# A change to a kernel

A Trainium2 kernel in raw Bass. Each change is traced through the code before it is run; then its result is given, and at the end why.

## The inputs

From the reference program:

~~~python
kernel_name = 'mk_xattn_ffn_d2_seqx_r8_b74d92'
~~~

The reference program's inputs, by name, type and shape:

~~~text
x: float32 [8, 128, 128]
ctx_1024: float32 [8, 128, 128]
L0_xattn_Wq1: float32 [128, 512]
L0_xattn_Wk1: float32 [128, 512]
L0_xattn_Wv1: float32 [128, 512]
L0_xattn_Wq2: float32 [128, 512]
L0_xattn_Wk2: float32 [128, 512]
L0_xattn_Wv2: float32 [128, 512]
L0_xattn_alpha_attn: float32 []
L0_xattn_Wout: float32 [512, 128]
L0_xattn_bout: float32 [128]
L0_ffn_Wg: float32 [128, 8]
L0_ffn_We: float32 [128, 128]
L0_ffn_be: float32 [128]
L1_xattn_Wq: float32 [128, 512]
L1_xattn_Wk: float32 [128, 512]
L1_xattn_Wv: float32 [128, 512]
L1_xattn_Wo: float32 [512, 128]
L1_xattn_bo: float32 [128]
L1_ffn_router_w: float32 [8, 128]
L1_ffn_W1: float32 [8, 128, 512]
L1_ffn_b1: float32 [8, 512]
L1_ffn_W2: float32 [8, 512, 128]
L1_ffn_b2: float32 [8, 128]
~~~

## The kernel

This version passes the check below. Parts that the changes do not touch are left out, as marked.

~~~python
from contextlib import ExitStack
import concourse.bass as bass
from concourse import mybir
ALU = mybir.AluOpType
ACT = mybir.ActivationFunctionType
AX = mybir.AxisListType
F32 = mybir.dt.float32
BF16 = mybir.dt.bfloat16
I32 = mybir.dt.int32
U32 = mybir.dt.uint32
F16 = mybir.dt.float16
EPS = 1e-5
def two_layers(nc, x, ctx_1024, L0_xattn_Wq1, L0_xattn_Wk1, L0_xattn_Wv1, L0_xattn_Wq2, L0_xattn_Wk2,
               L0_xattn_Wv2, L0_xattn_alpha_attn, L0_xattn_Wout, L0_xattn_bout, L0_ffn_Wg, L0_ffn_We,
               L0_ffn_be, L1_xattn_Wq, L1_xattn_Wk, L1_xattn_Wv, L1_xattn_Wo, L1_xattn_bo,
               L1_ffn_router_w, L1_ffn_W1, L1_ffn_b1, L1_ffn_W2, L1_ffn_b2, out):
    NT, P, D = x.shape
    INNER = L0_xattn_Wq1.shape[1]
    DH = 64
    H = INNER // DH
    C = INNER // P
    E = L0_ffn_Wg.shape[1]
    FF = L1_ffn_W1.shape[2]
    FC = FF // P
    T = NT * P
    SCALE = float(DH) ** -0.5
    CAP0 = T // E
    CAP1 = -(-(T * 5) // (E * 4))
    REM = CAP1 - P
    GR = -(-(E - 1) * REM // P)
    ST = E - 1 + GR
    PER = P // REM
    FAR = 2048.0
    ROW = 2 * D
# ... lines 35 to 37 left out
    with ctx:
        def sb(name, shape, dt=F32):
            return ctx.enter_context(nc.sbuf_tensor(name, shape, dt))
        def sems(names):
            return [ctx.enter_context(nc.semaphore(n)) for n in names.split()]
        m0, m1, s_even, s_odd, t_even, t_odd, o_a, o_b = [
            ctx.enter_context(nc.psum_tensor(n, [P, 512], F32))
            for n in ("m0", "m1", "s_even", "s_odd", "t_even", "t_odd", "o_a", "o_b")]
        s_bank, t_bank = (s_even, s_odd), (t_even, t_odd)
        def chunks(bank):
            return bank[:, :].rearrange("p (c n) -> p c n", c=C)
        ident = sb("ident", [P, P])
        ones = sb("ones", [P, P], BF16)
        before = sb("before", [P, P], BF16)
# ... lines 52 to 120 left out
        pick_id = sb("pick_id", [P, NT, 2, E], F16)
        at_rank = sb("at_rank", [P, NT, CAP1], F16)
        g_idx = sb("g_idx", [P, ST], U32)
        s_idx = sb("s_idx", [P, ST], U32)
# ... lines 125 to 135 left out
        rows_dram = nc.dram_tensor("rows_dram", [T, ROW], F32, kind="Internal").ap()
# ... lines 137 to 155 left out
        def half(n, par):
            return 2 * n - 1 + par
        def both(n):
            return 2 * n
# ... lines 160 to 170 left out
        pick_id_s, at_rank_s, idx_mm, g_idx_s, s_idx_s, rows_stored = sems(
            "pick_id_s at_rank_s idx_mm g_idx_s s_idx_s rows_stored")
# ... lines 173 to 179 left out
        def before_d1(k, c, d2_s, dl_s):
            return (dl_s, k - 1) if c else (d2_s, k)
# ... lines 182 to 185 left out
        ORDER = [5, 6, 7, 1, 2, 3, 4]
        GATHER_FOR = [[4], [8], [5], [6], [0, 7], [1], [2], [3]]
        GATHERS = [j for js in GATHER_FOR for j in js]
        ROWS_OF = {1: [4], 2: [5], 3: [6, 8], 4: [0], 5: [1], 6: [2], 7: [7, 3]}
        ROWS = [j for e in range(1, E) for j in ROWS_OF[e]]
        def rows_used(j):
            return (E - 1 - PER) * REM if j == E else P
        def experts_of(j):
            e0 = PER * (j - (E - 1))
            return slice(e0, min(e0 + PER, E - 1))
# ... lines 196 to 221 left out
            def next_tile(n):
                sp.wait_ge(n_xn, n)
                sp.wait_ge(xb_s, n)
                sp.dma_start(x_in[:, :], x[bass.ds(n, 1)].rearrange("a p d -> (a p) d")).then_inc(x_in_s, 16)
                sp.wait_ge(n_mm, n)
                sp.dma_start(ctx_in[:, :], ctx_1024[bass.ds(n, 1)].rearrange("a p d -> (a p) d")).then_inc(ctx_in_s, 16)
                sp.dma_start(w1[:, bass.ds(n, 1), :].rearrange("p a f -> p (a f)"),
                             w1_d[:, bass.ds(n, 1), :].rearrange("p a f -> p (a f)")).then_inc(w1_in, 16)
                sp.dma_start(w2[:, bass.ds(n, 1), :, :].rearrange("p a c n -> p (a c) n"),
                             w2_d[:, bass.ds(n, 1), :, :].rearrange("p a c n -> p (a c) n")).then_inc(w2_in, 16)
# ... lines 232 to 252 left out
        def _(pool):
# ... lines 254 to 256 left out
            nc.gpsimd.memset(eps_col[:, :], EPS).then_inc(const_s, 1)
            pool.wait_ge(const_s, 4)
            nc.gpsimd.affine_select(out=ident[:, :], in_=ident[:, :], compare_op=ALU.not_equal, fill=1.0, base=0,
                                    pattern=[[-1, P]], channel_multiplier=1).then_inc(const_s, 1)
            def rstd(mv, r, mv_s, r_s, n):
                pool.wait_ge(mv_s, both(n))
                nc.gpsimd.tensor_tensor(r[:, 0:1], mv[:, 1:2], eps_col[:, :], ALU.add).then_inc(r_s, 1)
                pool.wait_ge(r_s, both(n) - 1)
                nc.gpsimd.tensor_tensor(r[:, 1:2], r[:, 0:1], minus_half[:, :], ALU.pow).then_inc(r_s, 1)
            def residual(k):
                pool.wait_ge(x_in_s, 16 * (k + 1))
                nc.gpsimd.tensor_tensor(xb[:, :], x_in[:, :], bout_b[:, :], ALU.add).then_inc(xb_s, 1)
            rstd(mv_n, rstd_n, n_mv, n_rstd, 1)
            pool.dma_start(alpha[:, 0:1], L0_xattn_alpha_attn.rearrange("(a b) -> a b", a=1).broadcast_to([P, 1])).then_inc(alpha_in, 16)
            nc.gpsimd.affine_select(out=before[:, :], in_=ones[:, :], compare_op=ALU.is_gt, fill=0.0, base=0,
                                    pattern=[[1, P]], channel_multiplier=-1).then_inc(const_s, 1)
            nc.gpsimd.memset(pick_sum[:, :], 0.0).then_inc(const_s, 1)
            for e in range(E):
                nc.gpsimd.memset(first_first[:, e:e + 1], float(E - e)).then_inc(const_s, 1)
            pool.wait_ge(bout_in, 16)
            residual(0)
            def count_choice(n):
                pool.wait_ge(loc_mm, n)
                nc.gpsimd.tensor_tensor(pick_sum[:, :], pick_sum[:, :], pick[:, :], ALU.add).then_inc(pick_sum_s, 1)
            def x2_and_bias(n, c):
                pool.wait_ge(x2_s, n)
                if c:
                    pool.wait_ge(x3_s, n - 1)
                nc.gpsimd.tensor_tensor(xb2[:, :], x2[:, :], bo_b[:, :], ALU.add).then_inc(xb2_s, 1)
            def move_vl(n, c):
                pool.wait_ge(vl_sb, n)
                if c:
                    pool.wait_ge(ob_mm, n - 1)
                nc.gpsimd.tensor_tensor(pool_carrier[:, :], eps_col[:, :], eps_col[:, :], ALU.add)
                nc.gpsimd.tensor_copy(vl[:, :, :], vl_next[:, :, :]).then_inc(vl_moved, 1)
            def step(k, b, c, nxt):
# ... lines 293 to 302 left out
                if b:
                    x2_and_bias(nB, c)
                if c:
                    pool.wait_ge(x3_s, nC)
                    nc.gpsimd.tensor_copy(rows_all[:, bass.ds(k - 2, 1), D:2 * D].rearrange("p a d -> p (a d)"),
                                          x3[:, :]).then_inc(x3_all_s, 1)
                    pool.wait_ge(c_h, nC)
                    nc.gpsimd.tensor_copy(rows_all[:, bass.ds(k - 2, 1), 0:D].rearrange("p a d -> p (a d)"),
                                          h_c[:, :]).then_inc(h_all_s, 1)
                    pool.wait_ge(ct_sb, nC)
                    nc.gpsimd.tensor_copy(ht_all[:, bass.ts(k - 2, P)], h_ct[:, :]).then_inc(ht_all_s, 1)
                rstd(mv_b, rstd_b, b_mv, b_rstd, nA)
                if nxt:
                    pool.wait_ge(x1_s, nA)
                    residual(k + 1)
            step(0, False, False, True)
            nc.gpsimd.iota(token[:, 0, :], [[P, NT]], base=0, channel_multiplier=1,
                           allow_small_or_imprecise_dtypes=True).then_inc(const_s, 1)
            nc.gpsimd.iota(token[:, 1, :], [[P, NT]], base=-int(FAR), channel_multiplier=1,
                           allow_small_or_imprecise_dtypes=True).then_inc(const_s, 1)
            nc.gpsimd.iota(ranks_of[:, :], [[1, CAP1]], base=0, channel_multiplier=0,
                           allow_small_or_imprecise_dtypes=True).then_inc(const_s, 1)
            nc.gpsimd.memset(minus_one[:, :], -1.0)
            nc.gpsimd.memset(pick_id[:, :, :, :], 0.0).then_inc(const_s, 1)
            pool.wait_ge(stage_b_in, 96)
            step(1, True, False, True)
            with pool.Fori(2, NT - 1) as k:
                step(k, True, True, True)
            step(NT - 1, True, True, False)
            rstd(mv_2, rstd_2, b2_mv, b2_rstd, NT)
            pool.wait_ge(b2_rstd, both(NT))
            nc.gpsimd.tensor_tensor(minus_r2[:, :], rstd_2[:, 1:2], minus_one[:, :], ALU.mult).then_inc(b2_rstd, 1)
            rstd(mv_c, rstd_c, c_mv, c_rstd, NT - 1)
            move_vl(NT, True)
            x2_and_bias(NT, True)
            pool.wait_ge(w2_in, 16 * (NT + 1))
            pool.wait_ge(x3_all_s, NT - 2)
            for t in range(4):
                nc.gpsimd.tensor_tensor(b20_x[:, t, :], rows_all[:, t, D:2 * D], b20_b[:, :], ALU.add).then_inc(b20_x_s, 1)
            rstd(mv_c, rstd_c, c_mv, c_rstd, NT)
            pool.wait_ge(x3_s, NT)
            for t in range(4, NT):
                nc.gpsimd.tensor_tensor(b20_x[:, t, :], rows_all[:, t, D:2 * D], b20_b[:, :], ALU.add).then_inc(b20_x_s, 1)
            pool.wait_ge(rows_stored, 16 * NT)
            pool.wait_ge(g_idx_s, 1)
            for j in GATHERS:
                nc.gpsimd.indirect_dma_start(
                    out=xg[:, j, :], out_offset=None,
                    in_=rows_dram, in_offset=bass.IndirectOffsetOnAxis(ap=g_idx[:, j:j + 1], axis=0),
                    bounds_check=T - 1, oob_is_err=False).then_inc(xg_in[j], 16)
            pool.wait_ge(acc_out, 32)
            pool.wait_ge(s_idx_s, 1)
            for i, j in enumerate(ROWS):
                w = rows_used(j)
                pool.wait_ge(yr_sb, i + 1)
                nc.gpsimd.indirect_dma_start(
                    out=out.rearrange("t p d -> (t p) d"),
                    out_offset=bass.IndirectOffsetOnAxis(ap=s_idx[0:w, j:j + 1], axis=0),
                    in_=y_rows[0:w, j, :], in_offset=None, bounds_check=T - 1, oob_is_err=False).then_inc(out_s, 16)
            pool.wait_ge(out_s, 16 * ST)
        @block.scalar
        def _(act):
            act.dma_start(ctx_in[:, :], ctx_1024[0]).then_inc(ctx_in_s, 16)
            act.dma_start(bout_b[:, :], L0_xattn_bout.rearrange("(a d) -> a d", a=1).broadcast_to([P, D])).then_inc(bout_in, 16)
            act.dma_start(rw_rows[:, :], L1_ffn_router_w).then_inc(small_in, 16)
            act.dma_start(b1_rows[:, :], L1_ffn_b1.rearrange("e (c p) -> (e c) p", p=P)).then_inc(small_in, 16)
            act.dma_start(b2_rows[:, :], L1_ffn_b2).then_inc(small_in, 16)
            def out_of_psum(dst, src, mm, done, n):
                act.wait_ge(mm, n)
                nc.scalar.copy(dst, src).then_inc(done, 1)
            def queries(dst, src, mm, done, n):
                act.wait_ge(mm, n)
                nc.scalar.activation(dst, src, ACT.Copy, scale=-SCALE).then_inc(done, 1)
            def exp_half(par, low_s, tmm_before, n_before, done, n, by=-1.0):
                act.wait_ge(low_s, half(n, par))
                if not (isinstance(n_before, int) and n_before == 0):
                    act.wait_ge(tmm_before, half(n_before, par))
                for c in range(C):
                    last = nc.scalar.activation(probs[:, par, c, :], chunks(s_bank[par])[:, c, :], ACT.Exp,
                                                bias=low[:, par, c:c + 1], scale=by, accum_out=wsum[:, par, c:c + 1])
                last.then_inc(done, 1)
            def turned(par, tmm, tsb, n):
                act.wait_ge(tmm, half(n, par))
                nc.scalar.copy(probs_t[:, par, :, :], chunks(t_bank[par])).then_inc(tsb[par], 1)
            def by_head(bank):
                return bank[:, :].rearrange("p (h d) -> p h d", h=H)
            def gate_exp(n):
                act.wait_ge(g_less, n)
                nc.scalar.activation(lg[:, 1, :], lg[:, 0, :], ACT.Exp, accum_out=gate[:, 1:2]).then_inc(g_exp, 1)
            def step(k, b, c, nxt):
                nA, nB, nC = k + 1, k, k - 1
                if c:
                    turned(0, dl_tmm, dl_tsb, nC)
                if b:
                    out_of_psum(h_bt[:, :], o_b[:, 0:P], bt_mm, bt_sb, nB)
                if b:
                    queries(q1[:, :, :], chunks(m1), q1_mm, q1_sb, nA)
                    out_of_psum(v1[:, :, :], by_head(m0), v1_mm, v1_sb, nA)
                exp_half(0, d1_low, *before_d1(k, c, d2_tmm, dl_tmm), d1_exp, nA)
                exp_half(1, d1_low, *before_d1(k, c, d2_tmm, dl_tmm), d1_exp, nA)
                if b:
                    gate_exp(nB)
                    act.wait_ge(vl_moved, nB)
                out_of_psum(vl_next[:, :, :], by_head(m0), vl_mm, vl_sb, nA)
                if c:
                    out_of_psum(att_bt[:, :, :], chunks(o_b), ob_mm, ob_sb, nC)
                exp_half(0, d2_low, d1_tmm, nA, d2_exp, nA)
                turned(0, d1_tmm, d1_tsb, nA)
                if b:
                    out_of_psum(h_2t[:, :], o_b[:, 3 * P:4 * P], b2t_mm, b2t_sb, nB)
                turned(1, d1_tmm, d1_tsb, nA)
                exp_half(1, d2_low, d1_tmm, nA, d2_exp, nA)
                if b:
                    queries(ql[:, :, :], chunks(m0), ql_mm, ql_sb, nB)
                if c:
                    out_of_psum(h_ct[:, :], o_b[:, 0:P], ct_mm, ct_sb, nC)
                turned(0, d2_tmm, d2_tsb, nA)
                turned(1, d2_tmm, d2_tsb, nA)
                if c:
                    out_of_psum(lg_all[:, bass.ds(k - 2, 1), :].rearrange("p a e -> p (a e)"), o_b[:, P:P + E], cl_mm, cl_s, nC)
                if b:
                    exp_half(0, dl_low, d2_tmm, nA, dl_exp, nB)
                out_of_psum(att_at[:, :, :], chunks(o_a), oa_mm, oa_sb, nA)
                if b:
                    exp_half(1, dl_low, d2_tmm, nA, dl_exp, nB)
            queries(q2[:, :, :], chunks(m0), q2_mm, q2_sb, 1)
            act.wait_ge(alpha_in, 16)
            nc.scalar.activation(alpha[:, 1:2], alpha[:, 0:1], ACT.Exp, scale=-1.0).then_inc(alpha_exp, 1)
            step(0, False, False, True)
            step(1, True, False, True)
            with act.Fori(2, NT - 1) as k:
                step(k, True, True, True)
            step(NT - 1, True, True, False)
            def hidden0(u):
                c, t0, t1, bank = HID0[u]
                w = (t1 - t0) * P
                at = c * P if bank is m1 and t0 == NT - 1 else 0
                act.wait_ge(hid0_mm, u + 1 if t0 < NT - 1 else len(HID0))
                nc.scalar.activation(hid0[:, c, t0 * P:t1 * P], bank[:, at:at + w], ACT.Relu,
                                     bias=b1_t[:, c:c + 1]).then_inc(hid0_sb, 1)
            def token_exp(r, t0, t1):
                act.wait_ge(f_less, r)
                nc.scalar.activation(r_exp[:, t0:t1, :], r_less[:, t0:t1, :], ACT.Exp).then_inc(f_exp, 1)
# ... lines 446 to 453 left out
            out_of_psum(prob_row[:, 4 * P:G0 * P], s_odd[:, 0:(G0 - 4) * P], row_mm, row_sb, 2)
            out_of_psum(att_bt[:, :, :], chunks(o_b), ob_mm, ob_sb, NT - 1)
            out_of_psum(h_2t[:, :], t_even[:, 0:P], b2t_mm, b2t_sb, NT)
            hidden0(2)
            for c in range(0, C, 2):
                act.wait_ge(ql_mm, NT)
                nc.scalar.activation(ql[:, c:c + 2, :], chunks(m0)[:, c:c + 2, :], ACT.Copy, scale=-SCALE).then_inc(ql_sb, 1)
            exp_half(0, dl_low, dl_tmm, NT - 1, dl_exp, NT, minus_r2[:, :])
            exp_half(1, dl_low, dl_tmm, NT - 1, dl_exp, NT, minus_r2[:, :])
# ... lines 463 to 467 left out
            hidden0(4)
            out_of_psum(att_bt[:, :, :], chunks(o_b), ob_mm, ob_sb, NT)
            out_of_psum(prob_row[:, G0 * P:(NT - 1) * P], m1[:, 0:P], row_mm, row_sb, 3)
            hidden0(5)
# ... lines 472 to 479 left out
            def gathered(g):
                act.wait_ge(xgt_mm, g + 1)
                for i, j in enumerate(GATHER_FOR[g]):
                    src = t_odd[:, i * P:i * P + rows_used(j)]
                    if j < E - 1:
                        last = nc.scalar.copy(xg_t[:, j, 0:P], src)
                    else:
                        last = nc.scalar.copy(xg_t[:, experts_of(j), P:CAP1], src.rearrange("p (e r) -> p e r", r=REM))
                last.then_inc(xgt_sb, 1)
            def hidden(e):
                x = ORDER[e - 1]
                act.wait_ge(hid_mm, 2 * (e - 1) + 1)
                for c in range(2):
                    last = nc.scalar.activation(hid[:, e % 2, c, :], (m0, s_even)[e % 2][:, c * CAP1:(c + 1) * CAP1],
                                                ACT.Relu, bias=b1_t[:, x * FC + c:x * FC + c + 1])
                last.then_inc(hid_sb_act, 1)
            def expert_out(e):
                x = ORDER[e - 1]
                act.wait_ge(yt_mm, e)
                nc.scalar.activation(y_t[:, x - 1, :], t_even[:, 0:P], ACT.Identity, bias=b2_t[:, x:x + 1])
                nc.scalar.activation(y_last[:, x - 1, :], t_even[:, P:CAP1], ACT.Identity,
                                     bias=b2_t[:, x:x + 1]).then_inc(yt_sb, 1)
            gathered(0)
# ... lines 503 to 510 left out
        def _(dve):
            V = nc.vector
            def stats(src, stat, mv, mv_s, n):
                V.bn_stats(stat[:, :], src).then_inc(mv_s, 1)
                dve.wait_ge(mv_s, both(n) - 1)
                V.tensor_copy(carrier[:, :], stat[:, 0:1])
                V.bn_aggr(mv[:, :], stat[:, :]).then_inc(mv_s, 1)
            def normed(dst, src, mv, r, r_s, done, n):
                dve.wait_ge(r_s, both(n))
                V.tensor_scalar(dst, src, mv[:, 0:1], r[:, 1:2], ALU.subtract, ALU.mult).then_inc(done, 1)
            def copy(dst, src, mm, done, n):
                dve.wait_ge(mm, n)
                V.tensor_copy(dst, src).then_inc(done, 1)
            def lowest_half(par, mm, low_s, exp_before, n_before, n):
                dve.wait_ge(mm, n)
                if not (isinstance(n_before, int) and n_before == 0):
                    dve.wait_ge(exp_before, half(n_before, par))
                V.tensor_reduce(low[:, par, :], chunks(s_bank[par]), AX.X, ALU.min).then_inc(low_s, 1)
            def lowest(mm, low_s, exp_before, n_before, n):
                for par in range(2):
                    lowest_half(par, mm, low_s, exp_before, n_before, n)
            def divide(par, exp_s, rec, done, n, by):
                dve.wait_ge(exp_s, half(n, par))
                V.reciprocal(rsum[:, par, :], wsum[:, par, :]).then_inc(rec, 1)
                dve.wait_ge(rec, half(n, par))
                V.scalar_tensor_tensor(out=probs[:, par, :, :], in0=probs[:, par, :, :], scalar=by,
                                       in1=rsum[:, par, :].unsqueeze(2).broadcast_to([P, C, P]),
                                       op0=ALU.mult, op1=ALU.mult).then_inc(done, 1)
# ... lines 539 to 543 left out
            dve.wait_ge(alpha_exp, 1)
            V.tensor_scalar(alpha[:, 1:2], alpha[:, 1:2], 1.0, None, ALU.add).then_inc(alpha_s, 1)
            dve.wait_ge(alpha_s, 1)
            V.reciprocal(alpha[:, 2:3], alpha[:, 1:2]).then_inc(alpha_s, 1)
            dve.wait_ge(alpha_s, 2)
            V.tensor_scalar(alpha[:, 3:4], alpha[:, 2:3], -1.0, 1.0, ALU.mult, ALU.add).then_inc(alpha_s, 1)
            dve.wait_ge(rw_mm, 1)
            V.tensor_copy(rw_t[:, :], o_a[:, 0:E]).then_inc(small_s, 1)
            V.tensor_copy(b1_t[:, :], o_a[:, 64:64 + E * FC]).then_inc(small_s, 1)
            V.tensor_copy(b2_t[:, :], o_a[:, 128:128 + E]).then_inc(small_s, 1)
            def turned_odd(tmm, tsb, n):
                dve.wait_ge(tmm, both(n))
                V.tensor_copy(probs_t[:, 1, :, :], chunks(t_odd)).then_inc(tsb[1], 1)
            def by_head(bank):
                return bank[:, :].rearrange("p (h d) -> p h d", h=H)
            def centred(dst, src, mv, mv_s, done, n):
                dve.wait_ge(mv_s, both(n))
                V.tensor_scalar(dst, src, mv[:, 0:1], None, ALU.subtract).then_inc(done, 1)
            def gate_choice(n, y):
                dve.wait_ge(y_mm, n)
# ... lines 564 to 567 left out
                V.scalar_tensor_tensor(out=ybe[:, :], in0=y[:, 0:D], scalar=rstd_b[:, 1:2], in1=be_b[:, :],
                                       op0=ALU.mult, op1=ALU.add).then_inc(y_s, 1)
                dve.wait_ge(g_less, n)
                V.scalar_tensor_tensor(out=lg[:, 2, :], in0=lg[:, 0, :], scalar=0.0, in1=first_first[:, :],
# ... lines 572 to 575 left out
                dve.wait_ge(pick_sum_s, n - 1)
                V.tensor_scalar(pick[:, :], lg[:, 2, :], gate[:, 3:4], None, ALU.is_equal).then_inc(g_pick, 1)
            def gate_result(n, earlier):
                dve.wait_ge(g_exp, n)
# ... lines 580 to 589 left out
                V.scalar_tensor_tensor(out=x2[:, :], in0=ybe[:, :], scalar=gate[:, 5:6], in1=x1[:, :],
                                       op0=ALU.mult, op1=ALU.add).then_inc(x2_s, 1)
                dve.wait_ge(x2_s, n)
                stats(x2[:, :], stat_2, mv_2, b2_mv, n)
            def per_tile(w, t0, t1):
                return w[:, t0:t1].unsqueeze(2).broadcast_to([P, t1 - t0, E])
            def per_expert(w, t0, t1):
                return w[:, :].unsqueeze(1).broadcast_to([P, t1 - t0, E])
            chain = [0]
            def done(ins, meanwhile=None, t=None):
                chain[0] += 1
                ins.then_inc(f_dve, 1)
                if t is not None:
                    meanwhile(t)
                dve.wait_ge(f_dve, chain[0])
            def prob_less(t0, t1):
                dve.wait_ge(cl_s, t1)
                done(V.tensor_reduce(r_max[:, t0:t1], lg_all[:, t0:t1, :], AX.X, ALU.max))
                V.tensor_tensor(r_less[:, t0:t1, :], lg_all[:, t0:t1, :], per_tile(r_max, t0, t1), ALU.subtract).then_inc(f_less, 1)
            def step(k, b, c, nxt):
# ... lines 610 to 618 left out
                if not b:
                    dve.wait_ge(q1_mm, nA)
                    V.tensor_scalar(q1[:, :, :], chunks(m1), -SCALE, None, ALU.mult).then_inc(q1_sb, 1)
                    copy(v1[:, :, :], by_head(m0), v1_mm, v1_sb, nA)
                copy(k2[:, :, :], chunks(m1), k2_mm, k2_sb, nA)
# ... lines 624 to 635 left out
                if c:
                    dve.wait_ge(x3_mm, nC)
                    dve.wait_ge(xb2_s, nC)
                    V.tensor_tensor(x3[:, :], m0[:, 0:D], xb2[:, :], ALU.add).then_inc(x3_s, 1)
                    dve.wait_ge(x3_s, nC)
                    stats(x3[:, :], stat_c, mv_c, c_mv, nC)
# ... lines 642 to 654 left out
                if nxt:
                    dve.wait_ge(q2_mm, k + 2)
                    V.tensor_scalar(q2[:, :, :], chunks(m0), -SCALE, None, ALU.mult).then_inc(q2_sb, 1)
                if not nxt:
                    prob_less(0, G0)
# ... lines 660 to 666 left out
                dve.wait_ge(xb_s, nA)
                V.tensor_tensor(x1[:, :], m0[:, 0:D], xb[:, :], ALU.add).then_inc(x1_s, 1)
                dve.wait_ge(x1_s, nA)
                stats(x1[:, :], stat_b, mv_b, b_mv, nA)
# ... lines 671 to 674 left out
            dve.wait_ge(const_s, 7 + E)
            step(0, False, False, True)
            dve.wait_ge(stage_b_in, 96)
            step(1, True, False, True)
            with dve.Fori(2, NT - 1) as k:
                step(k, True, True, True)
            step(NT - 1, True, True, False)
            def prob_sum(r, t0, t1):
                dve.wait_ge(f_exp, r)
                done(V.tensor_reduce(r_sum[:, t0:t1], r_exp[:, t0:t1, :], AX.X, ALU.add))
                V.reciprocal(r_prob[:, t0:t1], r_sum[:, t0:t1]).then_inc(f_prob, 1)
            def choice_marks(r, t0, t1):
                dve.wait_ge(f_less, r)
                done(V.tensor_scalar(r_tmp[:, t0:t1, :], r_less[:, t0:t1, :], 0.0, None, ALU.is_ge))
                done(V.tensor_tensor(r_mark[:, t0:t1, :], r_tmp[:, t0:t1, :], per_expert(first_first, t0, t1), ALU.mult))
            def choice_picks(t0, t1):
                done(V.tensor_reduce(r_first[:, t0:t1], r_mark[:, t0:t1, :], AX.X, ALU.max))
                V.tensor_tensor(r_pick[:, t0:t1, :], r_mark[:, t0:t1, :], per_tile(r_first, t0, t1), ALU.is_equal).then_inc(f_pick, 1)
            def choices(r, t0, t1):
                choice_marks(r, t0, t1)
                choice_picks(t0, t1)
            def pick_ids(r, t0, t1):
                dve.wait_ge(f_pick, r)
                for w in range(2):
                    V.tensor_tensor(pick_id[:, t0:t1, w, 0:E - 1], r_pick[:, t0:t1, 1:E],
                                    token[:, w, t0:t1].unsqueeze(2).broadcast_to([P, t1 - t0, E - 1]),
                                    ALU.mult).then_inc(pick_id_s, 1)
            def before_earlier(t):
                w = (t + 1) * P
                V.tensor_scalar(ahead[:, t, 0:w], prob_row[:, 0:w], r_prob[:, t:t + 1], None, ALU.is_lt)
            def before_later(t):
                if t < G0 - 1:
                    w = (t + 1) * P
                    V.tensor_scalar(ahead[:, t, w:G0 * P], prob_row[:, w:G0 * P], r_prob[:, t:t + 1], None, ALU.is_le)
            def later_row(t):
                V.tensor_tensor(ahead[:, 0:t, t * P:(t + 1) * P], prob_row[:, t * P:(t + 1) * P].unsqueeze(1).broadcast_to([P, t, P]),
                                r_prob[:, 0:t].unsqueeze(2).broadcast_to([P, t, P]), ALU.is_le).then_inc(ahead_s, 1)
            def tied(t):
                V.scalar_tensor_tensor(out=ties[:, t, :], in0=prob_row[:, t * P:(t + 1) * P], scalar=r_prob[:, t:t + 1],
                                       in1=before[:, :], op0=ALU.is_equal, op1=ALU.mult).then_inc(ahead_s, 1)
            def ranks_before(t):
                before_earlier(t)
                before_later(t)
                tied(t)
# ... lines 719 to 730 left out
            for par in range(2):
                dve.wait_ge(dl_mm, NT)
                V.tensor_reduce(low_last[:, par, :], chunks(s_bank[par]), AX.X, ALU.min).then_inc(low_last_s, 1)
                dve.wait_ge(low_last_s, par + 1)
                V.tensor_scalar(low[:, par, :], low_last[:, par, :], rstd_2[:, 1:2], None, ALU.mult).then_inc(dl_low, 1)
            dve.wait_ge(x3_mm, NT - 1)
            dve.wait_ge(xb2_s, NT - 1)
            V.tensor_tensor(rows_all[:, NT - 2, D:2 * D], o_a[:, 0:D], xb2[:, :], ALU.add).then_inc(x3_s, 1)
            dve.wait_ge(x3_s, NT - 1)
            stats(rows_all[:, NT - 2, D:2 * D], stat_c, mv_c, c_mv, NT - 1)
# ... lines 741 to 747 left out
            dve.wait_ge(cl_mm, NT - 1)
            done(V.tensor_reduce(r_max[:, G0:NT - 1], m1[:, 0:E], AX.X, ALU.max))
            V.tensor_scalar(r_less[:, G0, :], m1[:, 0:E], r_max[:, G0:NT - 1], None, ALU.subtract).then_inc(f_less, 1)
            choice_marks(2, G0, NT - 1)
            prob_sum(2, G0, NT - 1)
            choice_picks(G0, NT - 1)
            before_later(4)
            tied(4)
            ranks_before(5)
            dve.wait_ge(row_sb, 3)
            dve.wait_ge(f_prob, 2)
            before_earlier(G0)
            dve.wait_ge(x3_mm, NT)
            dve.wait_ge(xb2_s, NT)
            V.tensor_tensor(rows_all[:, NT - 1, D:2 * D], m0[:, 0:D], xb2[:, :], ALU.add).then_inc(x3_s, 1)
            dve.wait_ge(x3_s, NT)
            stats(rows_all[:, NT - 1, D:2 * D], stat_c, mv_c, c_mv, NT)
            centred(h_c[:, :], rows_all[:, NT - 1, D:2 * D], mv_c, c_mv, c_h, NT)
            tied(G0)
            later_row(G0)
            dve.wait_ge(cl_mm, NT)
            done(V.tensor_reduce(r_max[:, NT - 1:NT], t_odd[:, 0:E], AX.X, ALU.max))
            dve.wait_ge(c_rstd, both(NT))
            V.tensor_scalar(r_less[:, NT - 1, :], t_odd[:, 0:E], r_max[:, NT - 1:NT], rstd_c[:, 1:2], ALU.subtract,
                            ALU.mult).then_inc(f_less, 1)
            normed(rows_all[:, NT - 1, 0:D], rows_all[:, NT - 1, D:2 * D], mv_c, rstd_c, c_rstd, h_all_s, NT)
            prob_sum(3, NT - 1, NT)
            choice_marks(3, NT - 1, NT)
            choice_picks(NT - 1, NT)
            dve.wait_ge(f_prob, 3)
            V.tensor_scalar(ahead[:, NT - 1, 0:T - P], prob_row[:, 0:T - P], r_prob[:, NT - 1:NT], None, ALU.is_lt)
            dve.wait_ge(row_sb, 4)
            V.tensor_scalar(ahead[:, NT - 1, T - P:T], prob_row[:, T - P:T], r_prob[:, NT - 1:NT], None, ALU.is_lt)
            tied(NT - 1)
            later_row(NT - 1)
            pick_ids(1, 0, G0)
            pick_ids(2, G0, NT - 1)
            pick_ids(3, NT - 1, NT)
            dve.wait_ge(rank_mm, 1)
            done(V.tensor_tensor(r_tmp[:, :, :], o_a[:, 0:NT * E].rearrange("p (t e) -> p t e", t=NT),
                                 r_pick[:, :, :], ALU.mult))
            done(V.tensor_reduce(r_pos[:, :], r_tmp[:, :, :], AX.X, ALU.add))
            for t in range(NT):
                V.tensor_scalar(at_rank[:, t, :], ranks_of[:, :], r_pos[:, t:t + 1], None, ALU.is_equal).then_inc(at_rank_s, 1)
            dve.wait_ge(idx_mm, 1)
            V.tensor_copy(g_idx[:, :], o_b[:, 0:ST]).then_inc(g_idx_s, 1)
            V.tensor_scalar(s_idx[:, :], o_b[:, ST:2 * ST], FAR, None, ALU.add).then_inc(s_idx_s, 1)
            dve.wait_ge(b20_x_s, NT)
            for g in range(2):
                dve.wait_ge(y0_mm, g + 1)
                V.tensor_tensor(acc[:, 4 * g:4 * g + 4, :], chunks((s_even, m1)[g]), b20_x[:, 4 * g:4 * g + 4, :],
                                ALU.add).then_inc(acc_s, 1)
            def hidden(e):
                x = ORDER[e - 1]
                dve.wait_ge(hid_mm, 2 * (e - 1) + 2)
                for c in range(2):
                    last = V.tensor_scalar(hid[:, e % 2, 2 + c, :], (m1, s_odd)[e % 2][:, c * CAP1:(c + 1) * CAP1],
                                           b1_t[:, x * FC + 2 + c:x * FC + 3 + c], 0.0, ALU.add, ALU.max)
                last.then_inc(hid_sb_dve, 1)
            def rows_out(e):
                for j in ROWS_OF[e]:
                    i, w = ROWS.index(j), rows_used(j)
                    dve.wait_ge(yr_mm, i + 1)
                    bank = m0 if j == 3 else (o_a, o_b, o_a)[2 if j == 2 else 1 if j == E - 1 else i % 2]
                    V.tensor_tensor(y_rows[0:w, j, :], bank[0:w, 0:D], xg[0:w, j, D:2 * D], ALU.add).then_inc(yr_sb, 1)
            for e in range(1, E):
                hidden(e)
                if e > 2:
                    rows_out(e - 2)
                if e == E - 2:
                    dve.wait_ge(b27_in, 32)
                    for j, r0, r1, bias in ((2, 0, P, b26_b), (E - 1, 2 * REM, 3 * REM, b26_b),
                                            (3, 0, P, b27_b), (E - 1, 3 * REM, P, b27_b)):
                        dve.wait_ge(xg_in[j], 16)
                        V.tensor_tensor(xg[r0:r1, j, D:2 * D], xg[r0:r1, j, D:2 * D], bias[r0:r1, :],
                                        ALU.add).then_inc(b27_x_s, 1)
            dve.wait_ge(b27_x_s, 4)
            rows_out(E - 2)
            rows_out(E - 1)
        @block.tensor
        def _(pe):
            mm = nc.tensor.matmul
            turn = nc.tensor.transpose
            xn_t, c_t = xc_t[:, 0, :], xc_t[:, 1, :]
            def project(bank, w, src, done):
                for c in range(C):
                    last = mm(chunks(bank)[:, c, :], w[:, c * P:(c + 1) * P], src, start=True, stop=True)
                last.then_inc(done, 1)
            def project_rows(bank, w, src, done):
                mm(bank[:, :], src, w[:, :], start=True, stop=True).then_inc(done, 1)
            def scores(q, kk, done):
                for c in range(C):
                    for par in range(2):
                        rows = slice(par * DH, (par + 1) * DH)
                        last = mm(chunks(s_bank[par])[:, c, :], q[rows, c, :], kk[rows, c, :], start=True, stop=True)
                last.then_inc(done, 1)
            def turn_half(par, w, done, n):
                pe.wait_ge(w, half(n, par))
                for c in range(C):
                    last = turn(chunks(t_bank[par])[:, c, :], probs[:, par, c, :], ident[:, :])
                last.then_inc(done, 1)
            def turn_probs(w, copied_before, n_before, done, n):
                for par in range(2):
                    if copied_before is not None:
                        pe.wait_ge(copied_before[par], n_before)
                    turn_half(par, w, done, n)
            def weigh(bank, v, copied, n, fresh, done):
                for par in range(2):
                    pe.wait_ge(copied[par], n)
                for c in range(C):
                    for par in range(2):
                        last = mm(chunks(bank)[par * DH:(par + 1) * DH, c, :], v[:, 2 * c + par, :], probs_t[:, par, c, :],
                                  start=(fresh and c == 0), stop=(done is not None), skip_group_check=True)
                if done is not None:
                    last.then_inc(done, 1)
            def both_copied(tsb, n):
                pe.wait_ge(tsb[0], n)
                pe.wait_ge(tsb[1], n)
            def join_heads(bank, att_t, w, done):
                for c in range(C):
                    last = mm(bank[:, 0:D], att_t[:, c, :], w[:, c, :], start=(c == 0), stop=(c == C - 1))
                last.then_inc(done, 1)
            def turn_next(n):
                pe.wait_ge(ctx_in_s, 16 * n)
                turn(chunks(t_odd)[:, 1, :], ctx_in[:, :], ident[:, :])
                pe.wait_ge(n_xn, n)
                turn(chunks(t_odd)[:, 0, :], xn[:, :], ident[:, :]).then_inc(n_mm, 1)
            def keep_awake(bank, times):
                for _ in range(times):
                    mm(bank[:, :], ones[:, :], ones[:, :].unsqueeze(1).broadcast_to([P, 4, P]), start=True, stop=True)
# ... lines 878 to 885 left out
            def loaded(k, at, s, n=16):
                if isinstance(k, int) and k == at:
                    pe.wait_ge(s, n)
            def step(k, b, c, nxt):
# ... lines 890 to 901 left out
                if b:
                    pe.wait_ge(b_h, nB)
                    turn(o_b[:, 0:P], h_b[:, :], ident[:, :]).then_inc(bt_mm, 1)
                    pe.wait_ge(x1_s, nB)
                loaded(k, 0, wv1_in)
                project_rows(m0, wv1, xn_t, v1_mm)
                if b:
                    loaded(k, 1, stage_b_in, 96)
                    pe.wait_ge(bt_sb, nB)
                    mm(o_b[:, P:P + D + E], h_bt[:, :], we_wg[:, :], start=True, stop=True).then_inc(y_mm, 1)
                loaded(k, 0, wk2_in)
                pe.wait_ge(q1_sb, nA)
# ... lines 914 to 918 left out
                pe.wait_ge(v1_sb, nA)
                project_rows(m0, wv, c_t, vl_mm)
                if b:
                    if not c:
                        pe.wait_ge(const_s, 7)
                    count_choices(nB)
                if c:
                    pe.wait_ge(y_s, nB)
                    pe.wait_ge(vl_moved, nC)
                    weigh(o_b, vl, dl_tsb, nC, True, ob_mm)
                pe.wait_ge(k2_sb, nA)
                pe.wait_ge(d1_exp, both(nA))
# ... lines 931 to 938 left out
                if c:
                    pe.wait_ge(ob_sb, nC)
                    pe.wait_ge(vl_sb, nA)
                    join_heads(m0, att_bt, wo, x3_mm)
                    pe.wait_ge(dl_tsb[1], nC)
                elif b:
                    pe.wait_ge(d2_tsb[1], nB)
                turn_half(1, d1_w, d1_tmm, nA)
                if b:
                    pe.wait_ge(b2_h, nB)
                    turn(o_b[:, 3 * P:4 * P], h_2[:, :], ident[:, :]).then_inc(b2t_mm, 1)
                loaded(k, 0, late_a_in, 32)
                pe.wait_ge(v2_sb, nA)
# ... lines 952 to 972 left out
                if c:
                    pe.wait_ge(c_h, nC)
                    turn(o_b[:, 0:P], h_c[:, :], ident[:, :]).then_inc(ct_mm, 1)
                turn_half(0, d2_w, d2_tmm, nA)
                if nxt:
                    pe.wait_ge(n_sb, k + 2)
                turn_half(1, d2_w, d2_tmm, nA)
                if c:
                    pe.wait_ge(ct_sb, nC)
                    mm(o_b[:, P:P + E], h_ct[:, :], rw_t[:, :], start=True, stop=True).then_inc(cl_mm, 1)
                if nxt:
                    if not b:
# ... lines 985 to 996 left out
            def first_projections():
                pe.wait_ge(n_sb, 1)
                pe.wait_ge(wq2_in, 16)
                project(m0, wq2, c_t, q2_mm)
                pe.wait_ge(wk1_in, 16)
                project(m1, wk1, xn_t, k1_mm)
            def count_choices(n, out=o_a[:, 0:E]):
                pe.wait_ge(g_pick, n)
                mm(out, before[:, :], pick[:, :], start=True, stop=False)
                pe.wait_ge(pick_sum_s, n - 1)
                mm(out, ones[:, :], pick_sum[:, :], start=False, stop=True).then_inc(loc_mm, 1)
            keep_awake(s_even, 3)
            first_projections()
# ... lines 1010 to 1012 left out
            turn(o_a[:, 128:128 + E], b2_rows[:, :], ident[0:E, 0:E]).then_inc(rw_mm, 1)
            step(0, False, False, True)
            step(1, True, False, True)
            with pe.Fori(2, NT - 1) as k:
                step(k, True, True, True)
            step(NT - 1, True, True, False)
            def hidden0(u):
                c, t0, t1, bank = HID0[u]
                w = (t1 - t0) * P
                at = c * P if bank is m1 and t0 == NT - 1 else 0
                mm(bank[:, at:at + w], w1[:, 0, c * P:(c + 1) * P], ht_all[:, t0 * P:t1 * P],
                   start=True, stop=True).then_inc(hid0_mm, 1)
            def probability_row(bank, t0, t1):
                for t in range(t0, t1):
                    last = turn(chunks(bank)[:, t - t0, :], r_prob[:, t:t + 1].broadcast_to([P, P]), ident[:, :])
                last.then_inc(row_mm, 1)
            def ranks(t, n, start=False, stop=False):
                return mm(o_a[:, n * E:(n + 1) * E], ahead[:, t, n * P:(n + 1) * P], r_pick[:, t, :],
                          start=start, stop=stop, skip_group_check=True)
            def tied(t, stop=False):
                return mm(o_a[:, t * E:(t + 1) * E], ties[:, t, :], r_pick[:, t, :],
                          start=False, stop=stop, skip_group_check=True)
            def out0(t, bank, done=None, chunks_of=range(FC)):
                for c in chunks_of:
                    last = mm(chunks(bank)[:, t % 4, :], hid0[:, c, t * P:(t + 1) * P], w2[:, 0, c, :],
                              start=(c == 0), stop=(c == FC - 1))
                if done is not None:
                    last.then_inc(done, 1)
            def ranks_of_tile(t):
                pe.wait_ge(ahead_s, t + 1)
                for n in range(G0):
                    ranks(t, n, start=(t == 0 and n == 0))
                tied(t)
            def ranks_of_later(t):
                pe.wait_ge(ahead_s, G0 + 2 * (t - G0) + 1)
                for n in range(t + 1):
                    ranks(t, n)
                tied(t)
                pe.wait_ge(ahead_s, G0 + 2 * (t - G0) + 2)
                for n in range(t):
                    last = ranks(n, t, stop=(t == NT - 1 and n == t - 1))
                return last
# ... lines 1055 to 1076 left out
            pe.wait_ge(vl_moved, NT - 1)
            weigh(o_b, vl, dl_tsb, NT - 1, True, ob_mm)
            pe.wait_ge(row_sb, 2)
            hidden0(2)
# ... lines 1081 to 1083 left out
            pe.wait_ge(x1_s, NT)
            project(m0, wq, h_2t[:, :], ql_mm)
            pe.wait_ge(ob_sb, NT - 1)
            pe.wait_ge(g_kept, NT)
# ... lines 1088 to 1102 left out
            ranks_of_tile(2)
            keep_awake(m0, 4)
            turn_half(0, dl_w, dl_tmm, NT)
            pe.wait_ge(c_h, NT - 1)
            turn(m1[:, P:2 * P], rows_all[:, NT - 2, 0:D], ident[:, :]).then_inc(ct_mm, 1)
            keep_awake(m0, 3)
            turn_half(1, dl_w, dl_tmm, NT)
            pe.wait_ge(ct_sb, NT - 1)
            mm(m1[:, 0:E], ht_all[:, (NT - 2) * P:(NT - 1) * P], rw_t[:, :], start=True, stop=True).then_inc(cl_mm, 1)
            hidden0(4)
            pe.wait_ge(vl_moved, NT)
            pe.wait_ge(hid0_sb, 4)
            weigh(o_b, vl, dl_tsb, NT, True, ob_mm)
            pe.wait_ge(f_prob, 2)
            probability_row(m1, G0, NT - 1)
            pe.wait_ge(dl_exp, both(NT))
            hidden0(5)
            pe.wait_ge(ob_sb, NT)
            pe.wait_ge(hid0_sb, 5)
            join_heads(m0, att_bt, wo, x3_mm)
            hidden0(6)
            pe.wait_ge(row_sb, 3)
            hidden0(7)
            ranks_of_tile(3)
            both_copied(dl_tsb, NT)
            pe.wait_ge(c_h, NT)
            turn(t_even[:, 0:P], h_c[:, :], ident[:, :]).then_inc(ct_mm, 1)
            ranks_of_tile(4)
            ranks_of_tile(5)
            pe.wait_ge(ct_sb, NT)
            mm(t_odd[:, 0:E], h_ct[:, :], rw_t[:, :], start=True, stop=True).then_inc(cl_mm, 1)
            pe.wait_ge(w2_in, 16 * (NT + 1))
            pe.wait_ge(hid0_sb, 8)
            out0(0, s_even)
            pe.wait_ge(h_all_s, NT - 1)
            turn(t_even[:, 0:P], rows_all[:, NT - 1, 0:D], ident[:, :]).then_inc(ct_mm, 1)
            out0(1, s_even, chunks_of=range(2))
            pe.wait_ge(f_prob, 3)
            pe.wait_ge(ct_sb, NT + 1)
            probability_row(t_even, NT - 1, NT)
            for u in range(8, 12):
                hidden0(u)
            out0(1, s_even, chunks_of=range(2, FC))
            pe.wait_ge(f_pick, 2)
            ranks_of_later(G0)
            pe.wait_ge(f_pick, 3)
            ranks_of_later(NT - 1).then_inc(rank_mm, 1)
            out0(2, s_even)
            pe.wait_ge(hid0_sb, 12)
            ids = o_b[:, 0:2 * ST].rearrange("p (w j) -> p w j", w=2)
            pe.wait_ge(const_s, 11 + E)
            pe.wait_ge(pick_id_s, 6)
            for half_of in (range(0, NT // 2), range(NT // 2, NT)):
                for t in half_of:
                    pe.wait_ge(at_rank_s, t + 1)
                    mm(ids[:, :, 0:E - 1], at_rank[:, t, 0:P], pick_id[:, t, :, 0:E - 1],
                       start=(t == 0), stop=(t == NT - 1), skip_group_check=True)
                for t in half_of:
                    for k in range(PER):
                        last = mm(ids[k * REM:(k + 1) * REM, :, E - 1:ST], at_rank[:, t, P:CAP1],
                                  pick_id[:, t, :, :].rearrange("p w (g k) -> p w g k", g=GR)[:, :, :, k],
                                  start=False, stop=(t == NT - 1), skip_group_check=True)
            last.then_inc(idx_mm, 1)
            out0(3, s_even, y0_mm)
            out0(4, m1)
            out0(5, m1)
            out0(6, m1)
            pe.wait_ge(row_sb, 4)
            pe.wait_ge(f_less, 3)
            def gathered(g):
                if g:
                    pe.wait_ge(xgt_sb, g)
                for i, j in enumerate(GATHER_FOR[g]):
                    pe.wait_ge(xg_in[j], 16)
                    w = rows_used(j)
                    last = turn(t_odd[:, i * P:i * P + w], xg[0:w, j, 0:D], ident[0:w, 0:w])
                last.then_inc(xgt_mm, 1)
            def hidden_first(t0, t1):
                for g in range(2):
                    for c in range(2):
                        f = 2 * g + c
                        last = mm((s_even, s_odd)[g][:, c * CAP1 + t0:c * CAP1 + t1], w1[:, ORDER[0], f * P:(f + 1) * P],
                                  xg_t[:, ORDER[0] - 1, t0:t1], start=True, stop=True)
                    if t1 == CAP1:
                        last.then_inc(hid_mm, 1)
            def hidden(e):
                pe.wait_ge(xgt_sb, e + 1)
                for g in range(2):
                    if e > 2:
                        pe.wait_ge((hid_sb_act, hid_sb_dve)[g], e - 2)
                    bank = ((m0, m1), (s_even, s_odd))[e % 2][g]
                    for c in range(2):
                        f = 2 * g + c
                        last = mm(bank[:, c * CAP1:(c + 1) * CAP1], w1[:, ORDER[e - 1], f * P:(f + 1) * P],
                                  xg_t[:, ORDER[e - 1] - 1, :], start=True, stop=True)
                    last.then_inc(hid_mm, 1)
            def expert_out(e):
                pe.wait_ge(hid_sb_act, e)
                pe.wait_ge(hid_sb_dve, e)
                if e > 1:
                    pe.wait_ge(yt_sb, e - 1)
                for c in range(FC):
                    last = mm(t_even[:, 0:CAP1], w2[:, ORDER[e - 1], c, :], hid[:, e % 2, c, :],
                              start=(c == 0), stop=(c == FC - 1))
                last.then_inc(yt_mm, 1)
            def rows(e):
                for j in ROWS_OF[e]:
                    i, w = ROWS.index(j), rows_used(j)
                    pe.wait_ge(yt_sb, e)
                    if i >= 2:
                        pe.wait_ge(yr_sb, i - 1)
                    src = y_t[:, j, :] if j < E - 1 else y_last[:, experts_of(j), :].rearrange("p e r -> p (e r)")
                    turn((o_a, o_b)[i % 2][0:w, 0:D], src, ident[:, :]).then_inc(yr_mm, 1)
            gathered(0)
            pe.wait_ge(acc_s, 1)
            pe.wait_ge(s_idx_s, 1)
            out0(NT - 1, m1, chunks_of=range(2))
            pe.wait_ge(xgt_sb, 1)
# ... lines 1221 to 1224 left out
            pe.wait_ge(xgt_sb, 2)
            hidden_first(P, CAP1)
            gathered(2)
            keep_awake(t_even, 2)
# ... lines 1229 to 1236 left out
            def straight_rows(out, e, t0, t1):
                for c in range(FC):
                    last = mm(out, hid[:, e % 2, c, t0:t1], w2[:, ORDER[e - 1], c, :], start=(c == 0), stop=(c == FC - 1))
                return last
# ... lines 1241 to 1244 left out
            pe.wait_ge(yr_sb, ROWS.index(2))
            turn(o_b[0:2 * REM, 0:D], y_last[:, 0:2, :].rearrange("p e r -> p (e r)"), ident[:, :])
            straight_rows(o_b[2 * REM:3 * REM, 0:D], E - 2, P, CAP1)
            pe.wait_ge(hid_sb_act, E - 1)
            pe.wait_ge(hid_sb_dve, E - 1)
            straight_rows(o_b[3 * REM:P, 0:D], E - 1, P, CAP1).then_inc(yr_mm, 1)
            straight_rows(m0[:, 0:D], E - 1, 0, P).then_inc(yr_mm, 1)
_INS = ['x', 'ctx_1024', 'L0_xattn_Wq1', 'L0_xattn_Wk1', 'L0_xattn_Wv1', 'L0_xattn_Wq2', 'L0_xattn_Wk2', 'L0_xattn_Wv2',
        'L0_xattn_alpha_attn', 'L0_xattn_Wout', 'L0_xattn_bout', 'L0_ffn_Wg', 'L0_ffn_We', 'L0_ffn_be', 'L1_xattn_Wq',
        'L1_xattn_Wk', 'L1_xattn_Wv', 'L1_xattn_Wo', 'L1_xattn_bo', 'L1_ffn_router_w', 'L1_ffn_W1', 'L1_ffn_b1',
        'L1_ffn_W2', 'L1_ffn_b2']
_OUTS = [((8, 128, 128), 'float32')]
def kernel(**inputs):
# ... lines 1258 to 1260 left out
    from concourse.bass_utils import run_bass_kernel_spmd as _run
    nc = _bacc.Bacc("TRN2", target_bir_lowering=False, num_devices=1)
    arrays, args = {}, []
    for name in _INS:
# ... lines 1265 to 1268 left out
        args.append(nc.dram_tensor(f"in_{name}_dram", a.shape, _mybir.dt.from_np(a.dtype), kind="ExternalInput").ap())
    for i, (shape, dtype) in enumerate(_OUTS):
        dt = _mybir.dt.from_np(_np.dtype(dtype))
        args.append(nc.dram_tensor(f"out_{i}_dram", shape, dt, kind="ExternalOutput").ap())
# ... lines 1273 to 1277 left out
~~~

## The check

Each version is built for the chip and then run in the instruction-level simulator with its race detector on. The run must end, and the outputs must be finite and agree with the reference within bounds. A version can fail by a data race, a semaphore race, a deadlock, NaN or inf, wrong values, a read of memory that it has not written, or a refusal by the build. The simulator fills memory that was never written with NaN and refuses most reads of bytes that still belong to an earlier tile.

## Change 1, to the kernel above

~~~diff
--- before.py
+++ after.py
@@ -345,7 +345,9 @@
                 nc.gpsimd.tensor_tensor(b20_x[:, t, :], rows_all[:, t, D:2 * D], b20_b[:, :], ALU.add).then_inc(b20_x_s, 1)
             pool.wait_ge(rows_stored, 16 * NT)
             pool.wait_ge(g_idx_s, 1)
-            for j in GATHERS:
+            for i, j in enumerate(GATHERS):
+                if i == 1:
+                    pool.wait_ge(g_idx_s, 2)
                 nc.gpsimd.indirect_dma_start(
                     out=xg[:, j, :], out_offset=None,
                     in_=rows_dram, in_offset=bass.IndirectOffsetOnAxis(ap=g_idx[:, j:j + 1], axis=0),
@@ -790,7 +792,9 @@
             for t in range(NT):
                 V.tensor_scalar(at_rank[:, t, :], ranks_of[:, :], r_pos[:, t:t + 1], None, ALU.is_equal).then_inc(at_rank_s, 1)
             dve.wait_ge(idx_mm, 1)
-            V.tensor_copy(g_idx[:, :], o_b[:, 0:ST]).then_inc(g_idx_s, 1)
+            V.tensor_copy(g_idx[:, 0:E - 1], o_b[:, 0:E - 1]).then_inc(g_idx_s, 1)
+            dve.wait_ge(idx_mm, 2)
+            V.tensor_copy(g_idx[:, E - 1:ST], o_b[:, E - 1:ST]).then_inc(g_idx_s, 1)
             V.tensor_scalar(s_idx[:, :], o_b[:, ST:2 * ST], FAR, None, ALU.add).then_inc(s_idx_s, 1)
             dve.wait_ge(b20_x_s, NT)
             for g in range(2):
@@ -1152,16 +1156,16 @@
             ids = o_b[:, 0:2 * ST].rearrange("p (w j) -> p w j", w=2)
             pe.wait_ge(const_s, 11 + E)
             pe.wait_ge(pick_id_s, 6)
-            for half_of in (range(0, NT // 2), range(NT // 2, NT)):
-                for t in half_of:
-                    pe.wait_ge(at_rank_s, t + 1)
-                    mm(ids[:, :, 0:E - 1], at_rank[:, t, 0:P], pick_id[:, t, :, 0:E - 1],
-                       start=(t == 0), stop=(t == NT - 1), skip_group_check=True)
-                for t in half_of:
-                    for k in range(PER):
-                        last = mm(ids[k * REM:(k + 1) * REM, :, E - 1:ST], at_rank[:, t, P:CAP1],
-                                  pick_id[:, t, :, :].rearrange("p w (g k) -> p w g k", g=GR)[:, :, :, k],
-                                  start=False, stop=(t == NT - 1), skip_group_check=True)
+            for t in range(NT):
+                pe.wait_ge(at_rank_s, t + 1)
+                last = mm(ids[:, :, 0:E - 1], at_rank[:, t, 0:P], pick_id[:, t, :, 0:E - 1],
+                          start=(t == 0), stop=(t == NT - 1), skip_group_check=True)
+            last.then_inc(idx_mm, 1)
+            for t in range(NT):
+                for k in range(PER):
+                    last = mm(ids[k * REM:(k + 1) * REM, :, E - 1:ST], at_rank[:, t, P:CAP1],
+                              pick_id[:, t, :, :].rearrange("p w (g k) -> p w g k", g=GR)[:, :, :, k],
+                              start=False, stop=(t == NT - 1), skip_group_check=True)
             last.then_inc(idx_mm, 1)
             out0(3, s_even, y0_mm)
             out0(4, m1)
~~~

### Trace

**Step 1: hunks in order.**
- Pool gather loop: now enumerated, with `pool.wait_ge(g_idx_s, 2)` before trip 1. It touches `g_idx`, `g_idx_s`, `xg` and `xg_in`.
- DVE: one copy of `o_b[:, 0:ST]` becomes two, columns 0:E-1 after `idx_mm` 1 and E-1:ST after `idx_mm` 2. Each adds 1 to `g_idx_s`. `s_idx` follows both.
- PE: two halves of tiles, alternating main and tail matmuls, become one main loop with an `idx_mm` increment and one tail loop with a second increment. All of it writes bank `o_b`.

**Step 2: constants.** The output shape gives NT=8, P=128. T=1024, and E=8 fits `ROWS_OF` (experts 1 to 7) and gather index 8. CAP1 = ceil(5120/32) = 160, REM = 32, GR = ceil(7·32/128) = 2, ST = 9, PER = 4. `ids` is `o_b[:, 0:18]` viewed as w=2, j=9. Main columns are 0..6 and 9..15. Tail columns are 7, 8 and 16, 17.

**Step 3: pool hunk.** `GATHERS` flattens to 4, 8, 5, 6, 0, 7, 1, 2, 3. Does trip 0 read only what the first copy wrote? It has j=4 and reads `g_idx[:, 4:5]`, inside 0:7, after `pool.wait_ge(g_idx_s, 1)`. Trip 1 has j=8, written by the second copy, and now waits for 2. Trip 5 has j=7 and the last trip has j=3; both come after that wait. Every column read has been written. The new `i` is rebound by the later `enumerate(ROWS)` and nothing between uses it.

**Step 4: semaphore counts.** The printed increments of `g_idx_s` both come from DVE, first copy then second. The second copy is issued only after `dve.wait_ge(idx_mm, 2)`. VectorE is a strict FIFO, so value 1 means the first copy is done and value 2 means both. `idx_mm` is raised twice by PE matmuls, which complete in program order. Value 1 means the last main matmul, value 2 the last tail matmul. No wait can be met by the wrong increment, and the order PE → DVE → Pool has no printed back edge, so no cycle arises there.

**Step 5: accumulation bits.** Does moving every tail matmul to the end disturb the sums? Only the t=0 main matmul has `start=True`. `at_rank[:, t, 0:P]` gives 128 output partitions, so it covers all four quadrants of the bank and clears their bits. The main loop sets bits for columns 0..6 and 9..15. The tail's t=0, k=0 matmul writes partitions 0..31, columns 7, 8, 16, 17, where the bits are clear, so it overwrites. k=1, 2, 3 do so on partitions 32..63, 64..95, 96..127. At t=1 (middle trips alike) they find their bits set and add; t=7 ends the sums. The sets of columns are disjoint, so the values are correct.

The tail reads `at_rank[:, t, P:CAP1]`, 32 columns. The main loop already waited for `at_rank_s` up to 8, and `pick_id_s` 6 and `const_s` were awaited before. The removed block's only wait, `at_rank_s, t + 1`, remains in the main loop.

**Step 6: operands.** The main operands are unchanged. `g_idx[:, 0:7]` from `o_b[:, 0:7]` is an fp32 PSUM read into a uint32 SBUF tile on VectorE, the same types as before, starting on an element boundary. `g_idx[:, 7:9]` likewise. Only the widths change and no new storage is added.

**Step 7: who touches bank `o_b` between `idx_mm` 1 and 2?** PE after the first increment:
`last.then_inc(idx_mm, 1)` / `for t in range(NT):` / `for k in range(PER):` / `last = mm(ids[k * REM:(k + 1) * REM, :, E - 1:ST], ...)`.
No wait stands between them. That is 32 matmuls, t=0 k=0 through t=7 k=3, all into `o_b`.

DVE on the same increment:
`dve.wait_ge(idx_mm, 1)` / `V.tensor_copy(g_idx[:, 0:E - 1], o_b[:, 0:E - 1])`.
This reads all 128 partitions, hence all four quadrants, of `o_b`.

Does anything order the copy against the tail matmuls? PE would need a wait on `g_idx_s` before t=0 k=0, or DVE one on `idx_mm` 2 before the first copy. Neither exists; the wait for 2 comes after the copy. The bytes differ (columns 0..6 read, columns 7, 8, 16, 17 written), so no value is wrong by overlap.

`o_b` is declared `[P, 512]` F32, 2 KiB per partition, one whole bank. The Trainium skill's PSUM page says a TensorE write and a VectorE read on the same bank and 32-partition quadrant at once raise a collision even at disjoint columns, and that guarding must go by bank and quadrant, not by address. Each tail matmul writes one quadrant, and the copy reads that quadrant too. This is an unordered pair in one bank.

**Step 8: does timing separate them?** The TensorE page gives a start-to-start floor of about 25 ns per small matmul. With 32 of them, the tail runs at least about 0.8 µs from the moment the first increment fires. DVE has only `s_idx`-side work after this point and its `at_rank` comparisons before it are complete, since PE waited for `at_rank_s` 8. DVE therefore stands at the wait and starts the copy while the tail is still streaming. The overlap is likely in time, besides being unordered.

**Step 9: the earlier form at this place.** There the sole `idx_mm` increment sat on the final tail matmul, so the copy followed all writes to `o_b`. The order that protected the bank was that increment, now moved before the tail. The second copy and the `s_idx` read still have it: they follow `idx_mm` 2. Later PE writes to `o_b` in the printed lines, the `rows` transposes among them, come after `pe.wait_ge(s_idx_s, 1)`, raised by DVE after both copies, so those are closed.

**Step 10: weighing.** The pool split, semaphore values, accumulation bits and operands all hold. The remaining fault is the DVE copy of `o_b[:, 0:E - 1]` against the 32 tail matmuls into the same bank and quadrants. It is unordered on every schedule and would be met before any gather runs. Left-out lines do not stand inside the changed PE or DVE sequences. Data would probably come out correct if the conflict were tolerated, so the forecast is a report of a PSUM bank conflict by the race detector.

Verdict before the run: it fails with a data race (chance of passing: 7 in 100).

### Result

The version failed with a data race.

~~~text
PsumBankConflict: PSUM bank conflict (core 0): DVE READ(o_b) and the earlier PE WRITE(o_b) both use PSUM bank 7, partitions 0-31, and nothing orders them: the earlier instruction is PE instruction #1091 and engine DVE is only synchronized with PE instructions through #1062.
Prior Instruction I-2397 :  PE Matmult out=[dt.float32@o_b_set+7:[[512, 32], [9, 2], [1, 2]]] in=[dt.float16@pick_id_set+112:[[128, 128], [4, 4]], dt.float16@at_rank_set+1248:[[1280, 128], [1, 32]]] start_tensor_calc=False stop_tensor_calc=True tile_size=(128, 32) tile_position=(0, 0) 
Current Instruction I-1441 : DVE TensorCopy wait:S[idx_mm]>=1 out=[dt.uint32@g_idx_set:[[9, 128], [1, 7]]] in=[dt.float32@o_b_set:[[512, 128], [1, 7]]]  update:S[g_idx_s]++1
~~~

## Trying a fix

Step 7 found this: the DVE read I-1441 (`[1, 7]`, `idx_mm` >= 1) meets PE #1091, 29 past #1062, so the tail matmul t=7, k=0, in bank 7, partitions 0-31. The tail must wait for `g_idx_s` 1; delaying the copy would undo the split.

~~~diff
--- before.py
+++ after.py
@@ -1162,4 +1162,5 @@
                           start=(t == 0), stop=(t == NT - 1), skip_group_check=True)
             last.then_inc(idx_mm, 1)
+            pe.wait_ge(g_idx_s, 1)
             for t in range(NT):
                 for k in range(PER):
~~~

The wait puts the first copy before all 32 tail writes; the second copy and `s_idx` still follow `idx_mm` 2. No cycle arises, since the copy needs only `idx_mm` 1, raised before the wait. Each second increment is ordered after its first. What remains is the second write of `g_idx` beside gather 0's read: different columns, 7:9 against 4, so a false overlap is unlikely. A pass is expected. Chance of passing: 91 in 100.

The patched version passed the check.

The run confirms that one PE wait cures the conflict: every tail matmul now follows the first copy; the patched version was not run on a chip. "The tail must wait for `g_idx_s` 1" is too strong, since a tail in another free bank would also separate the pair. Given up is the overlap of that copy with the tail; gather 0 may still overlap it.

## Why change 1 failed

PSUM must be guarded by bank and quadrant, not by address, as the Trainium skill's PSUM page states. In the original kernel the only `idx_mm` increment sat on the last tail matmul, so both index reads out of `o_b`, the one copy to `g_idx` and the `s_idx` read, followed the tail. Change 1 split the copy and let the first part start before the tail had ended.

A run on a chip would likely go wrong (not run): that page says such an overlap ends with status 1004 and that colliding readers mostly get wrong data, here the gather indices.

The trace in hindsight. The forecast before the run was right, and step 7 decided it. Step 8's remark that DVE has only `s_idx`-side work after this point is wrong, since the `acc` additions, `hidden` and `rows_out` follow, but the verdict does not depend on it. Step 4's "no printed back edge" is wrong too: `pe.wait_ge(at_rank_s, t + 1)` and `pe.wait_ge(s_idx_s, 1)` lead from DVE to PE. They close no cycle, since DVE raises `at_rank_s` before it waits for `idx_mm`, and PE waits for `s_idx_s` only after it has issued the whole tail. Step 10's guess that the data would probably come out correct holds only where the overlap does no harm; by the page that step 7 cites, a chip's reader can get wrong data even at disjoint columns. Step 8's overlap in time is an estimate and was not run on a chip, and its "at least" leaves out that the four `k` matmuls of one `t` use different column tiles, which may run together; the message settles only that nothing orders the pair. The failing run stops at this copy, so it does not confirm steps 3 to 5.

The patched version keeps the split gathers, both `idx_mm` increments and the tail with `start=False` after the whole main loop. Its pass supports steps 3 to 5 in the simulator.

To carry over. When a semaphore increment is moved ahead of later matmuls so that a reader can start sooner, check whether those matmuls still write the reader's PSUM bank and quadrant, even in other columns, with nothing that orders them after the read.
